# Moving the first layer's input projection (x turned, times W, plus bias) from the end of the adjacency phase into its early blocks

A Trainium2 kernel in raw Bass, reviewed for correctness before it was run.

## The reference

~~~python
import numpy as np
import jax
import jax.numpy as jnp
def _softmax(x, axis=-1):
    return jax.nn.softmax(x, axis=axis)
def _gelu(x):
    return jax.nn.gelu(x, approximate=True)
def _silu(x):
    return jax.nn.silu(x)
def _sigmoid(x):
    return jax.nn.sigmoid(x)
def _layernorm(x, axis=-1, eps=1e-5):
    m = jnp.mean(x, axis=axis, keepdims=True)
    v = jnp.var(x, axis=axis, keepdims=True)
    return (x - m) / jnp.sqrt(v + eps)
def _scatter_add(tgt, idx, src, axis=0):
    return tgt.at[idx].add(src)
def _segment_sum(src, seg, n):
    return jax.ops.segment_sum(src, seg, n)
kernel_name = 'mk_adj_resnorm_d4_adj_128_ca932c'
def setup_inputs(seed: int = 0):
    np.random.seed(seed)
    _w = jnp.asarray
    def _rec_inputs():
        import jax
        import jax.numpy as jnp
        _gk = jax.random.key(seed)
        x = -0.000929 + 1 * jax.random.normal(jax.random.fold_in(_gk, 1), (3327, 128), jnp.float32)
        _a = jax.random.bernoulli(jax.random.fold_in(_gk, 2), 0.00120228, (3327, 3327))
        _a = jnp.logical_or(_a, jnp.swapaxes(_a, -1, -2))
        _a = jnp.logical_or(_a, jnp.eye(3327, dtype=bool))
        _af = _a.astype(jnp.float32)
        _af = _af * jax.random.uniform(jax.random.fold_in(_gk, 3), (3327, 3327), jnp.float32, 0.05, 1)
        adj = _af
        return x, adj
    x, adj = _rec_inputs()
    def _L0_gnn_setup():
        import jax, jax.numpy as jnp
        import numpy as np
        N = 8192
        IN_F = 128
        OUT_F = 128
        key = jax.random.key(seed)
        k1, k2, k3, k4 = jax.random.split(key, 4)
        x = jax.random.normal(k1, (N, IN_F), dtype=jnp.float32)
        adj = jax.random.uniform(k2, (N, N), dtype=jnp.float32)
        lim = 1.0 / np.sqrt(IN_F)
        W = jax.random.uniform(k3, (OUT_F, IN_F), dtype=jnp.float32, minval=-lim, maxval=lim)
        b = jax.random.uniform(k4, (OUT_F,), dtype=jnp.float32, minval=-lim, maxval=lim)
        return {'x': x, 'adj': adj, 'W': W, 'b': b}
    _L0_gnn_all = _L0_gnn_setup()
    _L0_gnn_in = {k: v for k, v in _L0_gnn_all.items() if k in ('W', 'b', )}
    del _L0_gnn_all
    def _L1_gnn_setup():
        import jax, jax.numpy as jnp
        import numpy as np
        N = 1024
        D = 128
        H = 8
        key = jax.random.key(seed)
        ks = jax.random.split(key, 7)
        s = (D * H) ** (-0.5)
        return {'x': jax.random.normal(ks[0], (N, D), dtype=jnp.float32), 'spatial_encoding': jax.random.normal(ks[1], (N, N), dtype=jnp.float32), 'edge_encoding': jax.random.normal(ks[2], (N, N), dtype=jnp.float32), 'Wq': jax.random.normal(ks[3], (D * H, D), dtype=jnp.float32) * s, 'Wk': jax.random.normal(ks[4], (D * H, D), dtype=jnp.float32) * s, 'Wv': jax.random.normal(ks[5], (D * H, D), dtype=jnp.float32) * s, 'Wo': jax.random.normal(ks[6], (D, D * H), dtype=jnp.float32) * s}
    _L1_gnn_all = _L1_gnn_setup()
    _L1_gnn_in = {k: v for k, v in _L1_gnn_all.items() if k in ('Wq', 'Wk', 'Wv', 'Wo', )}
    del _L1_gnn_all
    def _L2_gnn_setup():
        import jax, jax.numpy as jnp
        import numpy as np
        N = 8192
        F = 128
        U = 128
        EDGE_P = 0.002
        def adj_norm(adj):
            a_hat = adj + jnp.eye(adj.shape[0], dtype=adj.dtype)
            d_inv_sqrt = jax.lax.rsqrt(jnp.sum(a_hat, axis=-1))
            return a_hat * d_inv_sqrt[:, None] * d_inv_sqrt[None, :]
        key = jax.random.key(seed)
        k1, k2, k3 = jax.random.split(key, 3)
        a = (jax.random.uniform(k1, (N, N)) < EDGE_P).astype(jnp.float32)
        adj = jnp.maximum(a, a.T)
        x = jax.random.normal(k2, (N, F), dtype=jnp.float32)
        W = jax.random.normal(k3, (F, U), dtype=jnp.float32) * 0.05
        b = jnp.zeros((U,), dtype=jnp.float32)
        return {'x': x, 'adj': adj, 'W': W, 'b': b}
    _L2_gnn_all = _L2_gnn_setup()
    _L2_gnn_in = {k: v for k, v in _L2_gnn_all.items() if k in ('W', 'b', )}
    del _L2_gnn_all
    def _L3_gnn_setup():
        import jax, jax.numpy as jnp
        import numpy as np
        N = 8192
        IN_DIM = 128
        OUT_DIM = 128
        DENSITY = 0.01
        key = jax.random.key(seed)
        kx, ka, kw, ks, kd = jax.random.split(key, 5)
        x = jax.random.normal(kx, (N, IN_DIM), dtype=jnp.float32) * 0.1
        adj_matrix = (jax.random.uniform(ka, (N, N)) < DENSITY).astype(jnp.float32)
        adj_matrix = jnp.maximum(adj_matrix, jnp.eye(N, dtype=jnp.float32))
        weight = jax.random.normal(kw, (OUT_DIM, IN_DIM), dtype=jnp.float32) * 0.05
        att_src = jax.random.normal(ks, (1, OUT_DIM), dtype=jnp.float32) * 0.1
        att_dst = jax.random.normal(kd, (1, OUT_DIM), dtype=jnp.float32) * 0.1
        return {'x': x, 'adj_matrix': adj_matrix, 'weight': weight, 'att_src': att_src, 'att_dst': att_dst}
    _L3_gnn_all = _L3_gnn_setup()
    _L3_gnn_in = {k: v for k, v in _L3_gnn_all.items() if k in ('weight', 'att_src', 'att_dst', )}
    del _L3_gnn_all
    return {
        "x": x,
        "adj": adj,
        "L0_gnn_W": _L0_gnn_in["W"],
        "L0_gnn_b": _L0_gnn_in["b"],
        "L1_gnn_Wq": _L1_gnn_in["Wq"],
        "L1_gnn_Wk": _L1_gnn_in["Wk"],
        "L1_gnn_Wv": _L1_gnn_in["Wv"],
        "L1_gnn_Wo": _L1_gnn_in["Wo"],
        "L2_gnn_W": _L2_gnn_in["W"],
        "L2_gnn_b": _L2_gnn_in["b"],
        "L3_gnn_weight": _L3_gnn_in["weight"],
        "L3_gnn_att_src": _L3_gnn_in["att_src"],
        "L3_gnn_att_dst": _L3_gnn_in["att_dst"],
    }
def reference(x, adj, L0_gnn_W, L0_gnn_b, L1_gnn_Wq, L1_gnn_Wk, L1_gnn_Wv, L1_gnn_Wo, L2_gnn_W, L2_gnn_b, L3_gnn_weight, L3_gnn_att_src, L3_gnn_att_dst):
    import jax
    import jax.numpy as jnp
    def _L0_gnn_ref(x, adj, W, b):
        import jax, jax.numpy as jnp
        import numpy as np
        N = 8192
        IN_F = 128
        OUT_F = 128
        h = x @ W.T + b
        a = adj + jnp.eye(adj.shape[0], dtype=adj.dtype)
        rowsum = a.sum(axis=1)
        r_inv_sqrt = jnp.where(rowsum > 0, rowsum ** (-0.5), 0.0)
        a_norm = a * r_inv_sqrt[:, None] * r_inv_sqrt[None, :]
        return a_norm @ h
    def _L1_gnn_ref(x, spatial_encoding, edge_encoding, Wq, Wk, Wv, Wo):
        import jax, jax.numpy as jnp
        import numpy as np
        N = 1024
        D = 128
        H = 8
        n, d = x.shape
        h = Wq.shape[0] // d
        scale = d ** (-0.5)
        q = (x @ Wq.T).reshape(d, n, h)
        k = (x @ Wk.T).reshape(d, n, h)
        v = (x @ Wv.T).reshape(d, n, h)
        a = jnp.einsum('dnh,dmh->dnm', q, k) * scale
        a = a + spatial_encoding + edge_encoding
        a = jax.nn.softmax(a, axis=2)
        out = jnp.einsum('dnm,dmh->dnh', a, v)
        out = out.reshape(n, h * d)
        return out @ Wo.T
    def _L2_gnn_ref(x, adj, W, b):
        import jax, jax.numpy as jnp
        import numpy as np
        N = 8192
        F = 128
        U = 128
        EDGE_P = 0.002
        def adj_norm(adj):
            a_hat = adj + jnp.eye(adj.shape[0], dtype=adj.dtype)
            d_inv_sqrt = jax.lax.rsqrt(jnp.sum(a_hat, axis=-1))
            return a_hat * d_inv_sqrt[:, None] * d_inv_sqrt[None, :]
        adj_n = adj_norm(adj)
        h = adj_n @ x
        h = h @ W + b
        return jax.nn.relu(h)
    def _L3_gnn_ref(x, adj_matrix, weight, att_src, att_dst):
        import jax, jax.numpy as jnp
        import numpy as np
        N = 8192
        IN_DIM = 128
        OUT_DIM = 128
        DENSITY = 0.01
        H = x @ weight.T
        alpha_src = jnp.sum(H * att_src[0], axis=-1)
        alpha_dst = jnp.sum(H * att_dst[0], axis=-1)
        C = alpha_src[None, :] + alpha_dst[:, None]
        Tau = adj_matrix.T * jnp.exp(jnp.maximum(0.2 * C, C))
        att_weights = Tau / jnp.sum(Tau, axis=1, keepdims=True)
        Z = adj_matrix.T * att_weights @ H
        return Z
    x = _layernorm(x + _L0_gnn_ref(x, adj, L0_gnn_W, L0_gnn_b), axis=-1)
    x = _layernorm(x + _L1_gnn_ref(x, adj, adj, L1_gnn_Wq, L1_gnn_Wk, L1_gnn_Wv, L1_gnn_Wo), axis=-1)
    x = _layernorm(x + _L2_gnn_ref(x, adj, L2_gnn_W, L2_gnn_b), axis=-1)
    x = _layernorm(x + _L3_gnn_ref(x, adj, L3_gnn_weight, L3_gnn_att_src, L3_gnn_att_dst), axis=-1)
    return x
_drawn_inputs = setup_inputs
def setup_inputs(seed=0):
    import zlib
    import numpy as np
    out = dict(_drawn_inputs(seed))
    spreads = {'L2_gnn_b': (0.0, 0.1)}
    factors = {'L1_gnn_Wq': 8.0, 'L1_gnn_Wk': 8.0, 'L1_gnn_Wv': 8.0, 'L1_gnn_Wo': 8.0}
    for name, (base, spread) in spreads.items():
        noise = np.random.default_rng([zlib.crc32(name.encode()), seed]).standard_normal(out[name].shape)
        drawn = base * np.exp(spread * noise) if base else spread * noise
        out[name] = jnp.asarray(drawn.astype(out[name].dtype))
    for name, factor in factors.items():
        out[name] = (out[name] * factor).astype(out[name].dtype)
    return out
~~~

## The kernel before

This version passed the check below.

Parts that the change does not touch are left out, as marked.

~~~python
from contextlib import ExitStack
import concourse.bass as bass
from concourse import mybir
F32 = mybir.dt.float32
F32R = mybir.dt.float32r
ALU = mybir.AluOpType
ACT = mybir.ActivationFunctionType
AX = mybir.AxisListType
P = 128
N = 3327
F = 128
BLOCKS = -(-N // P)
NP = BLOCKS * P
FULL = (BLOCKS - 1) * P
LAST = N - FULL
HALF = BLOCKS // 2
HEADS = 8
BATCHES = 128
QCOLS = HEADS * F
VG = HEADS + 1
SCALE = float(F) ** -0.5
EPS = 1e-5
BANK = 512
SPLITS = 2
PARTS = SPLITS * HEADS
KROWS = SPLITS * PARTS
SCORE_ROWS = KROWS + SPLITS
LOWER = P // 2
GROUPS = NP * P
VROWS = NP + 2
LOAD = 16
PART_BUFS = 3
NAT_BUFS = 4
TURN_BUFS = 3
EDGE_LOADS = 3
TILE_BUFS = 3
ACC_BUFS = 3
O_BUFS = 6
DEN_COLS = 6 * P
LEAK = 0.2
CHUNKS = ((24, 2), (0, 8), (8, 8), (16, 8))
ACROSS = 8
WIDTH = ACROSS * P
SHARE = WIDTH // 4
DVE_SLOTS = 2
ADJ_PARTS = ((0, 6), (6, 13), (13, 19), (19, BLOCKS))
ADJ_SLOTS = BLOCKS + 2
FEW_AT, KEYS_AT = 21, (13, 17)
FINISH_AT = 9
HIGH, BOUND, ADJ_BOUND = 30.0, 40.0, 5.0
ROUND = 1.0001
POOL_BLOCKS = (0, 3, 6, 9, 13, 16, 19, 22)
SETS = ((1, 2), (4, 5), (7, 8), (10, 11, 12), (14, 15), (17, 18), (20, 21), (23, 24, 25))
RING = 4
class Chain:
    def __init__(self, eng, sem):
        self.eng, self.sem, self.n = eng, sem, 0
    def __call__(self, ins):
        self.n += 1
        ins.then_inc(self.sem, 1)
        self.eng.wait_ge(self.sem, self.n)
class Memory:
    def __init__(self, nc, stack):
        self.nc, self.stack, self.used = nc, stack, []
        stack.callback(self.clear)
    def clear(self):
        if self.used:
            self.nc.clear_and_free_semaphores(self.used)
            self.nc.all_engine_barrier()
    def sb(self, name, shape, dt=F32):
        return self.stack.enter_context(self.nc.sbuf_tensor(name, list(shape), dt))
    def sem(self, name):
        self.used.append(self.nc.alloc_semaphore(name))
        return self.used[-1]
    def sems(self, name, n):
        return [self.sem(f"{name}{k}") for k in range(n)]
def bcast(ap, n):
    p, a = ap.shape
    return ap.unsqueeze(2).to_broadcast([p, a, n])
# ... lines 80 to 86 left out
class RowNorm:
# ... lines 88 to 97 left out
    def moments_of(self, nc, link, x, t):
        v, last = nc.vector, self.blocks(t)[-1]
        for i in self.blocks(t):
            ins = v.bn_stats(self.stats[:, i, :], x[:, i, :])
        link(ins)
        for i in self.blocks(t):
            ins = v.bn_aggr(self.moments[:, i, :], self.stats[:, i, :])
        link(ins)
        var = self.moments[:, self.blocks(t)[0]:last + 1, 1:2].rearrange("p i a -> p (i a)")
        v.tensor_scalar(self.columns(self.var, t), var, EPS, None, ALU.add).then_inc(self.var_ready, 1)
    def root(self, nc, act, t):
        act.wait_ge(self.var_ready, t + 1)
        nc.scalar.activation(self.columns(self.rstd, t), self.columns(self.var, t), ACT.Sqrt).then_inc(self.root_ready, 1)
    def scale(self, nc, dve, link, x, t):
        dve.wait_ge(self.root_ready, t + 1)
        inverse_root(nc, link, self.columns(self.rstd, t), self.columns(self.tmp, t), self.columns(self.var, t))
        for i in self.blocks(t):
            ins = nc.vector.tensor_scalar(x[:, i, :], x[:, i, :], self.moments[:, i, 0:1], self.rstd[:, i:i + 1],
                                          ALU.subtract, ALU.mult)
        ins.then_inc(self.normed, 1)
class Layer:
    def __init__(self, mem, name):
        self.w = mem.sb(name + "w", [P, F])
        self.z = mem.sb(name + "z", [P, BLOCKS, F])
        self.tile = [mem.sb(f"{name}tile{b}", [P, BLOCKS, P]) for b in range(TILE_BUFS)]
        self.w_loaded, self.loaded = mem.sem(name + "w_loaded"), mem.sems(name + "loaded", TILE_BUFS)
    def load(self, sp, adj_t, i):
        b = i % TILE_BUFS
        sp.dma_start(self.tile[b][:, :, :].rearrange("p j q -> p (j q)"), adj_t[i].rearrange("p j q -> p (j q)")
                     ).then_inc(self.loaded[b], LOAD)
class Projection:
    def __init__(self, mem):
        self.x_t = mem.sb("qkv_x_t", [P, NP])
        self.x_two = mem.sb("qkv_x_two", [P, BLOCKS // 2, 2, P])
        self.w_t = mem.sb("wqkv_t", [P, 3 * HEADS * P])
def adjacency_phase(nc, keep, x_in, w0, b0, b2, att_src, att_dst, adj, adj_t, o_rows, layer, proj):
    regular = adj[0:FULL].rearrange("(i p) m -> i p m", p=P)
    flat_t = adj_t.rearrange("i p j q -> i p (j q)")
    with ExitStack() as stack:
        mem = Memory(nc, stack)
        nat = [mem.sb(f"nat{b}", [P, NP]) for b in range(NAT_BUFS)]
        tr = [mem.sb(f"tr{b}", [P, NP]) for b in range(TURN_BUFS)]
        x_t, w_t = proj.x_t, proj.w_t[:, 0:F]
        tail = mem.sb("o_tail", [VG, P])
        positive, floor, tmp = (mem.sb("row_" + x, [P, BLOCKS]) for x in ("positive", "floor", "tmp"))
        zeroed, ident_made, x_loaded, kept_loaded = (mem.sem(x) for x in ("zeroed", "ident_made", "x_loaded", "kept_loaded"))
        bias_loaded, x_turned, x_copied = mem.sem("bias_loaded"), mem.sem("g0x_turned"), mem.sem("g0x_copied")
        projected, biased = mem.sem("g0projected"), mem.sem("g0biased")
        degrees, roots = mem.sem("degrees"), mem.sem("roots")
        loaded = mem.sems("adj_loaded", NAT_BUFS)
        padded, last_zeroed, summed = mem.sem("adj_padded"), mem.sem("adj_last_zeroed"), mem.sem("adj_summed")
        turned, copied = mem.sems("half_turned", 2), mem.sems("half_copied", 2)
        stored = mem.sems("adj_stored", TURN_BUFS)
        chain = mem.sem("adj_chain")
        ps = keep.ps
        w_bank = ps[:, 7 * BANK:7 * BANK + F]
        last = (BLOCKS - 1) % NAT_BUFS
        half = 4 * BANK
        block = stack.enter_context(nc.Block())
        def loads_of(i):
            return (i // NAT_BUFS + 1 + (i == BLOCKS - 1)) * LOAD
        @block.sync
        def _(sp):
            def load(i):
                b = i % NAT_BUFS
                if i < BLOCKS - 1:
                    sp.dma_start(nat[b][:, 0:N], regular[i]).then_inc(loaded[b], LOAD)
                else:
                    sp.wait_ge(last_zeroed, 1)
                    sp.dma_start(nat[b][0:112, 0:N], adj[FULL:FULL + 112]).then_inc(loaded[b], LOAD)
                    sp.dma_start(nat[b][112:LAST, 0:N], adj[FULL + 112:N]).then_inc(loaded[b], LOAD)
            def load_setup():
                sp.wait_ge(zeroed, 2)
                sp.dma_start(keep.x[:, 0:BLOCKS - 1, :], x_in[0:FULL].rearrange("(i p) f -> p i f", p=P)
                             ).then_inc(x_loaded, LOAD)
                sp.dma_start(keep.x[0:LAST, BLOCKS - 1, :], x_in[FULL:N]).then_inc(x_loaded, LOAD)
                sp.dma_start(layer.w[:, :], w0).then_inc(layer.w_loaded, LOAD)
                sp.dma_start(keep.bias0[:, :], b0.partition_broadcast(P)).then_inc(bias_loaded, LOAD)
                sp.dma_start(keep.bias2[:, :], b2.partition_broadcast(P)).then_inc(kept_loaded, LOAD)
                sp.dma_start(keep.att_src[:, :], att_src[0].partition_broadcast(P)).then_inc(kept_loaded, LOAD)
                sp.dma_start(keep.att_dst[:, :], att_dst.rearrange("a f -> f a")).then_inc(kept_loaded, LOAD)
                sp.dma_start(o_rows[:, N * P:NP * P], tail[:, :]).then_inc(kept_loaded, LOAD)
            for i in range(NAT_BUFS):
                load(i)
            for i in range(BLOCKS):
                if i == BLOCKS - NAT_BUFS:
                    load_setup()
                if i + NAT_BUFS < BLOCKS:
                    sp.wait_ge(turned[1], i + 1)
                    sp.wait_ge(summed, i + 1)
                    load(i + NAT_BUFS)
                for h in range(2):
                    sp.wait_ge(copied[h], i + 1)
                sp.dma_start(flat_t[i], tr[i % TURN_BUFS][:, :]).then_inc(stored[i % TURN_BUFS], LOAD)
            sp.wait_ge(kept_loaded, 4 * LOAD)
            sp.wait_ge(stored[0], LOAD)
            layer.load(sp, adj_t, 0)
            sp.wait_ge(stored[1], LOAD)
            layer.load(sp, adj_t, 1)
            sp.wait_ge(stored[2], LOAD)
            layer.load(sp, adj_t, 2)
            for b in range(TURN_BUFS):
                sp.wait_ge(stored[b], LOAD * len(range(b, BLOCKS, TURN_BUFS)))
        @block.tensor
        def _(pe):
            pe.wait_ge(ident_made, 2)
            pe.wait_ge(padded, NAT_BUFS)
            for i in range(BLOCKS):
                b = i % NAT_BUFS
                pe.wait_ge(loaded[b], loads_of(i))
                for h in range(2):
                    if i:
                        pe.wait_ge(copied[h], i)
                    for j in range(HALF * h, HALF * (h + 1)):
                        col = half * h + P * (j - HALF * h)
                        ins = nc.tensor.transpose(ps[:, col:col + P], nat[b][:, P * j:P * (j + 1)], keep.ident[:, :])
                    ins.then_inc(turned[h], 1)
            pe.wait_ge(x_loaded, 2 * LOAD)
            pe.wait_ge(layer.w_loaded, LOAD)
            pe.wait_ge(copied[0], BLOCKS)
            pe.wait_ge(copied[1], BLOCKS)
            for i in range(BLOCKS):
                if i == HALF:
                    nc.tensor.transpose(w_bank, layer.w[:, :], keep.ident[:, :]).then_inc(x_turned, 1)
                ins = nc.tensor.transpose(ps[:, P * i:P * (i + 1)], keep.x[:, i, :], keep.ident[:, :])
            ins.then_inc(x_turned, 1)
            pe.wait_ge(x_copied, 3)
            for i in range(BLOCKS):
                ins = nc.tensor.matmul(ps[:, P * i:P * (i + 1)], x_t[:, P * i:P * (i + 1)], w_t, start=True, stop=True)
            ins.then_inc(projected, 1)
        @block.scalar
        def _(act):
            for i in range(BLOCKS):
                b = i % TURN_BUFS
                if i >= TURN_BUFS:
                    act.wait_ge(stored[b], i // TURN_BUFS * LOAD)
                for h in range(2):
                    act.wait_ge(turned[h], i + 1)
                    nc.scalar.activation(tr[b][:, HALF * P * h:HALF * P * (h + 1)], ps[:, half * h:half * h + HALF * P],
                                         ACT.Copy).then_inc(copied[h], 1)
            act.wait_ge(x_turned, 2)
            nc.scalar.activation(x_t[:, 0:half], ps[:, 0:half], ACT.Copy).then_inc(x_copied, 1)
            act.wait_ge(degrees, 1)
            nc.scalar.activation(keep.deg2[:, :], keep.rowsum[:, :], ACT.Sqrt).then_inc(roots, 1)
            act.wait_ge(degrees, 2)
            nc.scalar.activation(keep.deg0[:, :], floor[:, :], ACT.Sqrt).then_inc(roots, 1)
        @block.gpsimd
        def _(pool):
            nc.gpsimd.memset(keep.ident[:, :], 0.0).then_inc(ident_made, 1)
            pool.wait_ge(ident_made, 1)
            nc.gpsimd.affine_select(out=keep.ident[:, :], in_=keep.ident[:, :], compare_op=ALU.not_equal,
                                    fill=1.0, base=0, pattern=[[-1, P]],
                                    channel_multiplier=1).then_inc(ident_made, 1)
        @block.vector
        def _(dve):
            v = nc.vector
            link = Chain(dve, chain)
            v.memset(keep.x[96:P, BLOCKS - 1, :], 0.0).then_inc(zeroed, 1)
            v.memset(tail[:, :], 1.0).then_inc(zeroed, 1)
            v.memset(keep.ones[:, :], 1.0)
            for b in range(NAT_BUFS):
                v.memset(nat[b][:, N:NP], 0.0).then_inc(padded, 1)
            dve.wait_ge(padded, NAT_BUFS)
            for i in range(BLOCKS):
                b = i % NAT_BUFS
                dve.wait_ge(loaded[b], loads_of(i))
                v.reduce_sum(keep.rowsum[:, i:i + 1], nat[b][:, 0:N], AX.X)
                v.tensor_reduce(keep.absmax[:, i:i + 1], nat[b][:, 0:N], axis=AX.X, op=ALU.max,
                                apply_absolute_value=True).then_inc(summed, 1)
                if i == BLOCKS - NAT_BUFS:
                    dve.wait_ge(turned[1], BLOCKS - NAT_BUFS)
                    dve.wait_ge(summed, BLOCKS - NAT_BUFS)
                    v.memset(nat[last][96:P, :], 0.0).then_inc(last_zeroed, 1)
            dve.wait_ge(summed, BLOCKS)
            v.tensor_scalar(keep.rowsum[:, :], keep.rowsum[:, :], 1.0, None, ALU.add).then_inc(degrees, 1)
            dve.wait_ge(degrees, 1)
            link(v.tensor_scalar(positive[:, :], keep.rowsum[:, :], 0.0, None, ALU.is_gt))
            v.tensor_scalar(floor[:, :], keep.rowsum[:, :], 1e-30, None, ALU.max).then_inc(degrees, 1)
            dve.wait_ge(x_turned, 2)
            v.tensor_copy(w_t, w_bank).then_inc(x_copied, 1)
            v.tensor_copy(x_t[:, half:NP], ps[:, half:NP]).then_inc(x_copied, 1)
            dve.wait_ge(projected, 1)
            dve.wait_ge(bias_loaded, LOAD)
            v.tensor_tensor(layer.z[:, :, :], ps[:, 0:NP].rearrange("p (i f) -> p i f", f=F),
                            keep.bias0[:, :].unsqueeze(1).to_broadcast([P, BLOCKS, F]), ALU.add).then_inc(biased, 1)
            dve.wait_ge(roots, 2)
            inverse_root(nc, link, keep.deg2[:, :], tmp[:, :], keep.rowsum[:, :])
            inverse_root(nc, link, keep.deg0[:, :], tmp[:, :], floor[:, :])
            link(v.tensor_tensor(keep.deg0[:, :], keep.deg0[:, :], positive[:, :], ALU.mult))
def first_phase(nc, keep, adj_t, factors, weights, layer, proj):
    x, z, deg = keep.x, layer.z, keep.deg0
    pairs, mid = BLOCKS // 2, BLOCKS // 2
    with ExitStack() as stack:
        mem = Memory(nc, stack)
        w = mem.sb("wqkv", [P, 3, HEADS, F])
        tmp = [mem.sb(f"g0tmp{b}", [P, F]) for b in range(2)]
        factor = [mem.sb(f"g0factor{b}", [P, len(POOL_BLOCKS), P]) for b in range(TILE_BUFS)]
        norm = RowNorm(mem, "g0", 2)
        w_loaded, w_turned, w_copied = mem.sem("wqkv_loaded"), mem.sem("wqkv_turned"), mem.sem("wqkv_copied")
        z_ready, acc_ready, added, done = (mem.sem("g0" + n) for n in ("z_ready", "acc_ready", "added", "done"))
        x_turned, x_copied = mem.sem("g0xn_turned"), mem.sem("g0xn_copied")
        made, kept = mem.sem("g0made"), mem.sems("g0kept", TILE_BUFS)
        chain = mem.sem("g0chain")
        ps = keep.ps
        acc = [ps[:, BANK * b:BANK * b + F] for b in range(ACC_BUFS)]
        x_bank = ps[:, BANK * ACC_BUFS:BANK * ACC_BUFS + 2 * P]
        w_sets = 3 * HEADS * P // BANK
        w_banks = 8 - ACC_BUFS - 1
        first_set = 2
        block = stack.enter_context(nc.Block())
        def w_bank(n):
            at = BANK * (ACC_BUFS + 1 + n % w_banks)
            return ps[:, at:at + BANK]
        @block.sync
        def _(sp):
            def store(k):
                sp.wait_ge(made, 2 * k + 2)
                sp.dma_start(factors[k], factor[k % TILE_BUFS][:, :, :]).then_inc(kept[k % TILE_BUFS], LOAD)
            for n, weight in enumerate(weights):
                sp.dma_start(w[:, n], weight.rearrange("(c h) f -> c h f", h=HEADS)).then_inc(w_loaded, LOAD)
            store(0)
            for i in range(TILE_BUFS, BLOCKS):
                sp.wait_ge(made, 2 * (i - TILE_BUFS) + 2)
                sp.wait_ge(acc_ready, i - TILE_BUFS + 1)
                layer.load(sp, adj_t, i)
                store(i - 2)
            store(BLOCKS - 2)
            store(BLOCKS - 1)
            for b in range(TILE_BUFS):
                sp.wait_ge(kept[b], len(range(b, BLOCKS, TILE_BUFS)) * LOAD)
        @block.tensor
        def _(pe):
            def turn_x(t):
                pe.wait_ge(norm.normed, t + 1)
                if t:
                    pe.wait_ge(x_copied, 2 * t)
                for b in range(2):
                    ins = nc.tensor.transpose(x_bank[:, P * b:P * (b + 1)], x[:, 2 * t + b, :], keep.ident[:, :])
                ins.then_inc(x_turned, 1)
            for i in range(BLOCKS):
                b, t = i % TILE_BUFS, i // 2
                pe.wait_ge(layer.loaded[b], (i // TILE_BUFS + 1) * LOAD)
                if i >= ACC_BUFS:
                    pe.wait_ge(added, i - ACC_BUFS + 1)
# ... lines 342 to 348 left out
                if 0 <= n < w_sets:
                    pe.wait_ge(w_loaded, 3 * LOAD)
                    if n >= w_banks:
                        pe.wait_ge(w_copied, n - w_banks + 1)
# ... lines 353 to 360 left out
        def _(act):
            per = len(POOL_BLOCKS) // 2
            def copy_x(t):
                act.wait_ge(x_turned, t + 1)
                nc.scalar.activation(proj.x_t[:, 2 * P * t:2 * P * (t + 1)], x_bank, ACT.Copy).then_inc(x_copied, 1)
                nc.scalar.activation(proj.x_two[:, t, :, :], x_bank.rearrange("p (r k) -> p k r", k=2), ACT.Copy
                                     ).then_inc(x_copied, 1)
            for i in range(BLOCKS):
                b, t = i % TILE_BUFS, i // 2
                act.wait_ge(layer.loaded[b], (i // TILE_BUFS + 1) * LOAD)
                if i >= TILE_BUFS:
                    act.wait_ge(kept[b], i // TILE_BUFS * LOAD)
                for n in range(2):
                    of = POOL_BLOCKS[per * n]
                    nc.scalar.activation(factor[b][:, per * n:per * (n + 1), :],
                                         layer.tile[b][:, of:of + 3 * per - 2:3, :], ACT.Exp, scale=2.0).then_inc(made, 1)
                n = i - first_set
                if 0 <= n < w_sets:
                    act.wait_ge(w_turned, n + 1)
                    nc.scalar.activation(proj.w_t[:, BANK * n:BANK * (n + 1)], w_bank(n), ACT.Copy).then_inc(w_copied, 1)
                if i % 2:
                    if t >= 1:
# ... lines 383 to 386 left out
        def _(dve):
# ... lines 388 to 393 left out
            for i in range(BLOCKS):
                b, t = i % 2, i // 2
                dve.wait_ge(acc_ready, i + 1)
                if i >= 2:
                    dve.wait_ge(done, i - 1)
                v.tensor_tensor(tmp[b][:, :], acc[i % ACC_BUFS], z[:, i, :], ALU.add).then_inc(added, 1)
                dve.wait_ge(added, i + 1)
                v.scalar_tensor_tensor(out=x[:, i, :], in0=tmp[b][:, :], scalar=deg[:, i:i + 1], in1=x[:, i, :],
                                       op0=ALU.mult, op1=ALU.add).then_inc(done, 1)
                if b:
                    dve.wait_ge(done, i + 1)
                    norm.moments_of(nc, link, x, t)
                    norm.scale(nc, dve, link, x, t)
def projection_phase(nc, keep, proj, parts_of, norms_of, v_ext):
    x_t, w_t = proj.x_t, proj.w_t.rearrange("p (n h c) -> p n h c", n=3, h=HEADS)
    with ExitStack() as stack:
# ... lines 410 to 464 left out
        def _(pe):
            pe.wait_ge(padded, 2)
            for u in range(units):
                for odd in range(2):
# ... lines 469 to 471 left out
                    for c in range(0, QCOLS, BANK):
                        ins = nc.tensor.matmul(slot(n)[:, c:c + BANK], proj.x_two[:, u // 2, odd, :],
                                               w_t[:, u % 2, c // P:(c + BANK) // P, :].rearrange("p h c -> p (h c)"),
                                               start=True, stop=True)
                    ins.then_inc(projected, 1)
                g = v_group_after(u)
                if g is not None:
                    begin, end = v_groups[g]
                    for h in range(HEADS):
                        if HEADS * g + h >= 2:
                            pe.wait_ge(v_copied, HEADS * g + h - 1)
                        nc.tensor.matmul(v_bank(h, end - begin), w_t[:, 2, h, :], x_t[:, begin:end],
                                         start=True, stop=True).then_inc(v_projected, 1)
        @block.scalar
        def _(act):
            act.wait_ge(ones_set, 2)
            for u in range(units):
# ... lines 489 to 491 left out
                for odd in range(2):
                    n = 2 * u + odd
                    act.wait_ge(projected, n + 1)
                    nc.scalar.activation(part(b, 0, odd), by_head(slot(n)), ACT.Copy).then_inc(rounded, 1)
                    if n >= 2:
                        act.wait_ge(normed, n - 1)
# ... lines 498 to 513 left out
        def _(dve):
            v = nc.vector
            v.memset(proj.x_two[:, units // 2 - 1, 1, P - 1:P], 0.0).then_inc(padded, 1)
            v.memset(x_t[:, N:NP], 0.0).then_inc(padded, 1)
            for u in range(units):
                b = u % PART_BUFS
# ... lines 520 to 537 left out
K_LOADS, Q_LOADS = SPLITS, KROWS // HEADS
def row_max_phase(nc, keep, adj, k_parts, q_parts, top, k_rows):
    k_of, q_of = by_batch(k_parts), by_batch(q_parts)
    with ExitStack() as stack:
# ... lines 542 to 574 left out
        def _(pe):
            with pe.Fori(0, BLOCKS) as i:
                with pe.Fori(0, pairs) as t:
                    for b in range(2):
                        pe.wait_ge(loaded[b], (i * pairs + t + 1) * ((K_LOADS + Q_LOADS) * LOAD))
                        for s, (j, n) in enumerate(blocks_of):
                            pe.wait_ge(maxed[s], i * BATCHES + 2 * t + b)
                            nc.tensor.matmul(ps[:, BANK * s:BANK * s + n * P], q_tile[b][:, :].bitcast(F32R),
                                             k_tile[b][:, P * j:P * (j + n)].bitcast(F32R),
                                             start=True, stop=True).then_inc(scored[s], 1)
            for b in range(2):
                pe.wait_ge(topped[b], BLOCKS * pairs)
# ... lines 587 to 593 left out
        def _(act):
            act.wait_ge(padded, 1)
            with act.Fori(0, BLOCKS) as i:
                act.wait_ge(nat_loaded, (i + 1) * (3 * LOAD))
                nc.scalar.activation(nat[:, :], nat[:, :], ACT.Copy, scale=2.0 / SCALE).then_inc(nat_scaled, 1)
        @block.vector
        def _(dve):
# ... lines 601 to 720 left out
def attention_phase(nc, keep, ring, k_tile, pool_blocks, k_parts, q_parts, q_shift, v_ext, o_rows):
# ... lines 722 to 756 left out
    with ExitStack() as stack:
# ... lines 758 to 796 left out
        def _(sp):
# ... lines 798 to 825 left out
            def all_scored(done):
                sp.wait_ge(scores_ready[False], done * n_dve)
                if n_pool:
                    sp.wait_ge(scores_ready[True], done * n_pool)
            def store(c, ready, d, b):
                sp.wait_ge(acc_read, ready)
                for g in range(4):
                    batch, at = (d, CHUNKS[c][0] * P + SHARE * g) if many(c) == 1 else (4 * d + g, CHUNKS[c][0] * P)
                    sp.dma_start(o_of[batch, :, at:at + SHARE], o_tile[b][32 * g:32 * g + VG, :]).then_inc(stored[b], LOAD)
            def next_part(c, part):
                ring.load(sp, c + 1, part, n_pool > 0)
# ... lines 837 to 839 left out
            for part in range(len(ADJ_PARTS)):
                sp.wait_ge(ring.loaded[part], ring.ready(0, part, True))
                if not n_pool:
                    ring.load(sp, 0, part, False)
# ... lines 844 to 966 left out
        def _(act):
            nc.scalar.activation(warm[:, :], keep.ones[:, :], ACT.Exp)
            with act.Fori(0, units_before[-1] // 2) as pair:
                for k in range(units):
                    b, j = divmod(k, BLOCKS)
                    unit = pair * 2 + b
                    if by_pool[j]:
                        act.wait_ge(scores_ready[True], unit * n_pool + (pool_rank[j] + 1))
                        nc.scalar.activation(probs(k), score(j), ACT.Exp, scale=SCALE).then_inc(scores_exped, 1)
                    elif j == sets[set_of[j]][-1]:
# ... lines 977 to 979 left out
        def _(pool):
            if n_pool:
                for c in range(len(CHUNKS)):
                    with pool.Fori(units_before[c] // 2, units_before[c + 1] // 2) as pair:
                        for k in range(units):
                            b, j = divmod(k, BLOCKS)
                            if by_pool[j]:
                                if b == 0 and j in (begin for begin, _ in ADJ_PARTS):
                                    pool.wait_ge(ring.loaded[ring.part_of[j]], ring.ready(c, ring.part_of[j], True))
                                pool.wait_ge(scores_exped, (pair * 2 + b) * n_pool + (pool_rank[j] + 1))
                                nc.gpsimd.tensor_tensor(beside(c, probs(k)), beside(c, probs(k)), adj_of(c, j),
                                                        ALU.mult).then_inc(multiplied, 1)
        @block.vector
        def _(dve):
# ... lines 994 to 999 left out
            for c in range(len(CHUNKS)):
                with dve.Fori(units_before[c] // 2, units_before[c + 1] // 2) as pair:
                    for k in range(units):
# ... lines 1003 to 1007 left out
                        if not by_pool[j]:
                            dve.wait_ge(scores_ready[False], unit * n_dve + (dve_rank[j] + 1))
                            v.scalar_tensor_tensor(
                                out=beside(c, probs(k)), in0=beside(c, score(j)), scalar=SCALE / 2, in1=adj_of(c, j),
                                op0=ALU.mult, op1=ALU.add).then_inc(added, 1)
                        if j == FINISH_AT:
                            finish(1 - b, unit)
# ... lines 1015 to 1032 left out
def output_phase(nc, keep, wo, o_rows, adj_t, w2, second):
# ... lines 1034 to 1036 left out
    with ExitStack() as stack:
# ... lines 1038 to 1055 left out
        def _(sp):
            for i in range(BLOCKS):
                if i == 1:
                    sp.dma_start(w[:, :, :].rearrange("p c h -> p (c h)"), wo).then_inc(w_loaded, LOAD)
                if i == 2:
                    sp.dma_start(second.w[:, :], w2).then_inc(second.w_loaded, LOAD)
                if i >= O_BUFS:
                    sp.wait_ge(turned, i - O_BUFS + 1)
# ... lines 1064 to 1068 left out
        def _(pe):
            def turn_x(t):
                pe.wait_ge(norm.normed, t + 1)
                if t:
                    pe.wait_ge(x_copied, t)
                for b in range(2):
                    ins = nc.tensor.transpose(x_bank[:, P * b:P * (b + 1)], x[:, 2 * t + b, :], keep.ident[:, :])
                ins.then_inc(x_turned, 1)
            def project(t):
                pe.wait_ge(x_copied, t + 1)
                if t:
                    pe.wait_ge(z_ready, t)
                else:
                    pe.wait_ge(second.w_loaded, LOAD)
                for b in range(2):
                    ins = nc.tensor.matmul(xw_bank[:, F * b:F * (b + 1)], x_t[t % 2][:, P * b:P * (b + 1)],
                                           second.w[:, :], start=True, stop=True)
                ins.then_inc(xw_done, 1)
            pe.wait_ge(w_loaded, LOAD)
            for h in range(HEADS):
                ins = nc.tensor.transpose(ps[:, P * h:P * (h + 1)], w[:, :, h], keep.ident[:, :])
            ins.then_inc(w_turned, 1)
            pe.wait_ge(w_copied, 1)
            for t in range(pairs):
                for i in (2 * t, 2 * t + 1):
                    pe.wait_ge(scaled, i + 1)
                    if i >= 2:
                        pe.wait_ge(copied, i - 1)
                    for h in range(HEADS):
                        at = QCOLS * (i % 2) + P * h
                        ins = nc.tensor.transpose(ps[:, at:at + P], o[i % O_BUFS][:, h, :], keep.ident[:, :])
                    ins.then_inc(turned, 1)
                for i in (2 * t, 2 * t + 1):
                    pe.wait_ge(copied, i + 1)
                    if i >= 2:
                        pe.wait_ge(added, i - 1)
                    at = BANK * (4 + i % 2)
                    for h in range(HEADS):
                        ins = nc.tensor.matmul(ps[:, at:at + F], o_t[i % 2][:, h, :], w_t[:, h, :],
                                               start=h == 0, stop=h == HEADS - 1)
                    ins.then_inc(projected, 1)
                if t >= 1:
                    turn_x(t - 1)
# ... lines 1112 to 1117 left out
        def _(act):
            def copy_x(t):
                act.wait_ge(x_turned, t + 1)
                if t >= 2:
                    act.wait_ge(xw_done, t - 1)
                nc.scalar.activation(x_t[t % 2][:, :], x_bank, ACT.Copy).then_inc(x_copied, 1)
            for t in range(pairs):
                for i in (2 * t, 2 * t + 1):
                    act.wait_ge(turned, i + 1)
                    if i >= 2:
                        act.wait_ge(projected, i - 1)
                    nc.scalar.activation(o_t[i % 2][:, :, :].rearrange("p h r -> p (h r)"),
                                         ps[:, QCOLS * (i % 2):QCOLS * (i % 2 + 1)], ACT.Copy).then_inc(copied, 1)
                if t >= 1:
                    copy_x(t - 1)
# ... lines 1133 to 1135 left out
        def _(dve):
            v = nc.vector
            link = Chain(dve, chain)
            def divide(i):
# ... lines 1140 to 1143 left out
                v.tensor_tensor(row[:, 0:HEADS, :], row[:, 0:HEADS, :],
                                inv[i % 2][:, :].unsqueeze(1).to_broadcast([P, HEADS, P]), ALU.mult).then_inc(scaled, 1)
            def scale_z(t):
                dve.wait_ge(xw_done, t + 1)
# ... lines 1148 to 1150 left out
            dve.wait_ge(w_turned, 1)
            v.tensor_copy(w_t[:, :, :].rearrange("p h f -> p (h f)"), ps[:, 0:QCOLS]).then_inc(w_copied, 1)
            divide(1)
            for t in range(pairs):
# ... lines 1155 to 1157 left out
                for i in (2 * t, 2 * t + 1):
                    dve.wait_ge(projected, i + 1)
                    at = BANK * (4 + i % 2)
                    v.tensor_tensor(x[:, i, :], ps[:, at:at + F], x[:, i, :], ALU.add).then_inc(added, 1)
                dve.wait_ge(added, 2 * t + 2)
                norm.moments_of(nc, link, x, t)
# ... lines 1164 to 1168 left out
def second_phase(nc, keep, adj_t, adj, w3, second, edge):
    x, deg, bias = keep.x, keep.deg2, keep.bias2
    pairs = BLOCKS // 2
    with ExitStack() as stack:
# ... lines 1173 to 1189 left out
        def _(sp):
            sp.dma_start(edge.w[:, :], w3).then_inc(edge.w_loaded, LOAD)
            for i in range(TILE_BUFS, BLOCKS):
                sp.wait_ge(acc_ready, i - TILE_BUFS + 1)
# ... lines 1194 to 1197 left out
        def _(pe):
            def turn_x(t):
                pe.wait_ge(norm.normed, t + 1)
                if t:
                    pe.wait_ge(x_copied, t)
                for b in range(2):
                    ins = nc.tensor.transpose(x_bank[:, P * b:P * (b + 1)], x[:, 2 * t + b, :], keep.ident[:, :])
                ins.then_inc(x_turned, 1)
            def project(t):
                pe.wait_ge(x_copied, t + 1)
                if t:
                    pe.wait_ge(h_copied, 2 * t)
                for b in range(2):
                    nc.tensor.matmul(h_bank[:, F * b:F * (b + 1)], x_t[t % 2][:, P * b:P * (b + 1)], edge.w_t[:, :],
                                     start=True, stop=True)
                nc.tensor.matmul(dst_bank, edge.by_dst[:, :], x_t[t % 2][:, :], start=True, stop=True).then_inc(h_done, 1)
            for i in range(BLOCKS):
                b, t = i % TILE_BUFS, i // 2
# ... lines 1216 to 1222 left out
                if i == 0:
                    pe.wait_ge(edge.w_loaded, LOAD)
                    nc.tensor.transpose(w_bank, edge.w[:, :], keep.ident[:, :]).then_inc(w_turned, 1)
                elif i == 1:
                    pe.wait_ge(att_set, 1)
                    pe.wait_ge(w_copied, 1)
                    nc.tensor.matmul(w_bank, edge.w[:, :], edge.att[:, :], start=True, stop=True).then_inc(by_dst_done, 1)
                elif i == 3:
                    pe.wait_ge(by_dst_copied, 1)
# ... lines 1232 to 1239 left out
        def _(act):
            def copy_x(t):
                act.wait_ge(x_turned, t + 1)
                if t >= 2:
                    act.wait_ge(h_done, t - 1)
                nc.scalar.activation(x_t[t % 2][:, :], x_bank, ACT.Copy).then_inc(x_copied, 1)
            def copy_h(t):
                act.wait_ge(h_done, t + 1)
                nc.scalar.activation(edge.h[:, 2 * t:2 * t + 2, :].rearrange("p i f -> p (i f)"), h_bank, ACT.Copy
                                     ).then_inc(h_copied, 1)
                nc.scalar.activation(edge.dst[:, 2 * P * t:2 * P * (t + 1)], dst_bank, ACT.Copy).then_inc(h_copied, 1)
            for t in range(pairs):
                if t >= 1:
# ... lines 1253 to 1260 left out
        def _(dve):
            v = nc.vector
            link = Chain(dve, chain)
            def sum_src(t):
                dve.wait_ge(h_copied, 2 * t + 2)
                v.tensor_tensor(by_src[t % 2][:, :, :], edge.h[:, 2 * t:2 * t + 2, :],
                                keep.att_src[:, :].unsqueeze(1).to_broadcast([P, 2, F]), ALU.mult).then_inc(by_src_set, 1)
                dve.wait_ge(by_src_set, t + 1)
                v.reduce_sum(edge.src[:, 2 * t:2 * t + 2], by_src[t % 2][:, :, :], AX.X).then_inc(src_summed, 1)
# ... lines 1270 to 1431 left out
class Kept:
    def __init__(self, mem):
        self.ps = mem.stack.enter_context(mem.nc.psum_tensor("ps", [P, 8 * BANK], F32))
# ... lines 1435 to 1441 left out
def program(nc, x, adj, w0, b0, wq, wk, wv, wo, w2, b2, w3, att_src, att_dst, out):
    def scratch(name, shape, dt=F32):
        return nc.dram_tensor(name, shape, dt).ap()
# ... lines 1445 to 1483 left out
INPUTS = ("x", "adj", "L0_gnn_W", "L0_gnn_b", "L1_gnn_Wq", "L1_gnn_Wk", "L1_gnn_Wv", "L1_gnn_Wo", "L2_gnn_W",
          "L2_gnn_b", "L3_gnn_weight", "L3_gnn_att_src", "L3_gnn_att_dst")
def kernel(**inputs):
# ... lines 1487 to 1491 left out
    for name in INPUTS:
        a = np.ascontiguousarray(inputs[name])
        arrays["in_" + name] = a
        args.append(nc.dram_tensor("in_" + name, a.shape, mybir.dt.from_np(a.dtype), kind="ExternalInput").ap())
    args.append(nc.dram_tensor("out", (N, F), F32, kind="ExternalOutput").ap())
# ... lines 1497 to 1500 left out
~~~

## The change

The adjacency phase streams 26 row blocks of `adj` through SBUF, transposes them and stores the result, and formerly computed `x @ W.T + b` only after the last block. The change loads x, W and the biases right after the first four adjacency loads and runs the projection on TensorE and ScalarE before block `SETUP_AT = 3`, in the same two PSUM halves that the adjacency transposes use. ScalarE now makes every PSUM copy of the projection and VectorE adds the bias in SBUF at block 6. The projection then overlaps the streaming instead of forming a serial tail.

~~~diff
--- before.py
+++ after.py
@@ -30,8 +30,9 @@
 VROWS = NP + 2
 LOAD = 16
 PART_BUFS = 3
 NAT_BUFS = 4
+SETUP_AT = 3
 TURN_BUFS = 3
 EDGE_LOADS = 3
 TILE_BUFS = 3
 ACC_BUFS = 3
@@ -141,17 +142,17 @@
         tail = mem.sb("o_tail", [VG, P])
         positive, floor, tmp = (mem.sb("row_" + x, [P, BLOCKS]) for x in ("positive", "floor", "tmp"))
         zeroed, ident_made, x_loaded, kept_loaded = (mem.sem(x) for x in ("zeroed", "ident_made", "x_loaded", "kept_loaded"))
         bias_loaded, x_turned, x_copied = mem.sem("bias_loaded"), mem.sem("g0x_turned"), mem.sem("g0x_copied")
-        projected, biased = mem.sem("g0projected"), mem.sem("g0biased")
+        projected, z_copied = mem.sem("g0projected"), mem.sem("g0z_copied")
         degrees, roots = mem.sem("degrees"), mem.sem("roots")
         loaded = mem.sems("adj_loaded", NAT_BUFS)
         padded, last_zeroed, summed = mem.sem("adj_padded"), mem.sem("adj_last_zeroed"), mem.sem("adj_summed")
         turned, copied = mem.sems("half_turned", 2), mem.sems("half_copied", 2)
         stored = mem.sems("adj_stored", TURN_BUFS)
         chain = mem.sem("adj_chain")
         ps = keep.ps
-        w_bank = ps[:, 7 * BANK:7 * BANK + F]
+        w_bank = ps[:, HALF * P:HALF * P + F]
         last = (BLOCKS - 1) % NAT_BUFS
         half = 4 * BANK
         block = stack.enter_context(nc.Block())
         def loads_of(i):
@@ -178,11 +179,10 @@
                 sp.dma_start(keep.att_dst[:, :], att_dst.rearrange("a f -> f a")).then_inc(kept_loaded, LOAD)
                 sp.dma_start(o_rows[:, N * P:NP * P], tail[:, :]).then_inc(kept_loaded, LOAD)
             for i in range(NAT_BUFS):
                 load(i)
+            load_setup()
             for i in range(BLOCKS):
-                if i == BLOCKS - NAT_BUFS:
-                    load_setup()
                 if i + NAT_BUFS < BLOCKS:
                     sp.wait_ge(turned[1], i + 1)
                     sp.wait_ge(summed, i + 1)
                     load(i + NAT_BUFS)
@@ -199,45 +199,64 @@
             for b in range(TURN_BUFS):
                 sp.wait_ge(stored[b], LOAD * len(range(b, BLOCKS, TURN_BUFS)))
         @block.tensor
         def _(pe):
+            def project_x():
+                pe.wait_ge(x_loaded, 2 * LOAD)
+                pe.wait_ge(layer.w_loaded, LOAD)
+                for h in range(2):
+                    pe.wait_ge(copied[h], SETUP_AT)
+                    if h == 0:
+                        nc.tensor.transpose(w_bank, layer.w[:, :], keep.ident[:, :])
+                    for j in range(HALF):
+                        at = half * h + P * j
+                        ins = nc.tensor.transpose(ps[:, at:at + P], keep.x[:, HALF * h + j, :], keep.ident[:, :])
+                    ins.then_inc(x_turned, 1)
+                for h in range(2):
+                    pe.wait_ge(x_copied, 3)
+                    for j in range(HALF):
+                        at, i = half * h + P * j, HALF * h + j
+                        ins = nc.tensor.matmul(ps[:, at:at + P], x_t[:, P * i:P * (i + 1)], w_t, start=True, stop=True)
+                    ins.then_inc(projected, 1)
             pe.wait_ge(ident_made, 2)
             pe.wait_ge(padded, NAT_BUFS)
             for i in range(BLOCKS):
                 b = i % NAT_BUFS
+                if i == SETUP_AT:
+                    project_x()
                 pe.wait_ge(loaded[b], loads_of(i))
                 for h in range(2):
                     if i:
                         pe.wait_ge(copied[h], i)
+                    if i == SETUP_AT:
+                        pe.wait_ge(z_copied, h + 1)
                     for j in range(HALF * h, HALF * (h + 1)):
                         col = half * h + P * (j - HALF * h)
                         ins = nc.tensor.transpose(ps[:, col:col + P], nat[b][:, P * j:P * (j + 1)], keep.ident[:, :])
                     ins.then_inc(turned[h], 1)
-            pe.wait_ge(x_loaded, 2 * LOAD)
-            pe.wait_ge(layer.w_loaded, LOAD)
-            pe.wait_ge(copied[0], BLOCKS)
-            pe.wait_ge(copied[1], BLOCKS)
-            for i in range(BLOCKS):
-                if i == HALF:
-                    nc.tensor.transpose(w_bank, layer.w[:, :], keep.ident[:, :]).then_inc(x_turned, 1)
-                ins = nc.tensor.transpose(ps[:, P * i:P * (i + 1)], keep.x[:, i, :], keep.ident[:, :])
-            ins.then_inc(x_turned, 1)
-            pe.wait_ge(x_copied, 3)
-            for i in range(BLOCKS):
-                ins = nc.tensor.matmul(ps[:, P * i:P * (i + 1)], x_t[:, P * i:P * (i + 1)], w_t, start=True, stop=True)
-            ins.then_inc(projected, 1)
         @block.scalar
         def _(act):
+            def copy_x():
+                for h in range(2):
+                    act.wait_ge(x_turned, h + 1)
+                    nc.scalar.activation(x_t[:, HALF * P * h:HALF * P * (h + 1)], ps[:, half * h:half * h + HALF * P],
+                                         ACT.Copy).then_inc(x_copied, 1)
+                    if h == 0:
+                        nc.scalar.activation(w_t, w_bank, ACT.Copy).then_inc(x_copied, 1)
+                for h in range(2):
+                    act.wait_ge(projected, h + 1)
+                    nc.scalar.activation(layer.z[:, HALF * h:HALF * (h + 1), :].rearrange("p i f -> p (i f)"),
+                                         ps[:, half * h:half * h + HALF * P], ACT.Copy).then_inc(z_copied, 1)
             for i in range(BLOCKS):
                 b = i % TURN_BUFS
+                if i == SETUP_AT:
+                    copy_x()
                 if i >= TURN_BUFS:
                     act.wait_ge(stored[b], i // TURN_BUFS * LOAD)
                 for h in range(2):
                     act.wait_ge(turned[h], i + 1)
                     nc.scalar.activation(tr[b][:, HALF * P * h:HALF * P * (h + 1)], ps[:, half * h:half * h + HALF * P],
                                          ACT.Copy).then_inc(copied[h], 1)
-            act.wait_ge(x_turned, 2)
-            nc.scalar.activation(x_t[:, 0:half], ps[:, 0:half], ACT.Copy).then_inc(x_copied, 1)
             act.wait_ge(degrees, 1)
             nc.scalar.activation(keep.deg2[:, :], keep.rowsum[:, :], ACT.Sqrt).then_inc(roots, 1)
             act.wait_ge(degrees, 2)
             nc.scalar.activation(keep.deg0[:, :], floor[:, :], ACT.Sqrt).then_inc(roots, 1)
@@ -263,8 +282,13 @@
                 dve.wait_ge(loaded[b], loads_of(i))
                 v.reduce_sum(keep.rowsum[:, i:i + 1], nat[b][:, 0:N], AX.X)
                 v.tensor_reduce(keep.absmax[:, i:i + 1], nat[b][:, 0:N], axis=AX.X, op=ALU.max,
                                 apply_absolute_value=True).then_inc(summed, 1)
+                if i == 2 * SETUP_AT:
+                    dve.wait_ge(z_copied, 2)
+                    dve.wait_ge(bias_loaded, LOAD)
+                    v.tensor_tensor(layer.z[:, :, :], layer.z[:, :, :],
+                                    keep.bias0[:, :].unsqueeze(1).to_broadcast([P, BLOCKS, F]), ALU.add)
                 if i == BLOCKS - NAT_BUFS:
                     dve.wait_ge(turned[1], BLOCKS - NAT_BUFS)
                     dve.wait_ge(summed, BLOCKS - NAT_BUFS)
                     v.memset(nat[last][96:P, :], 0.0).then_inc(last_zeroed, 1)
@@ -272,15 +296,8 @@
             v.tensor_scalar(keep.rowsum[:, :], keep.rowsum[:, :], 1.0, None, ALU.add).then_inc(degrees, 1)
             dve.wait_ge(degrees, 1)
             link(v.tensor_scalar(positive[:, :], keep.rowsum[:, :], 0.0, None, ALU.is_gt))
             v.tensor_scalar(floor[:, :], keep.rowsum[:, :], 1e-30, None, ALU.max).then_inc(degrees, 1)
-            dve.wait_ge(x_turned, 2)
-            v.tensor_copy(w_t, w_bank).then_inc(x_copied, 1)
-            v.tensor_copy(x_t[:, half:NP], ps[:, half:NP]).then_inc(x_copied, 1)
-            dve.wait_ge(projected, 1)
-            dve.wait_ge(bias_loaded, LOAD)
-            v.tensor_tensor(layer.z[:, :, :], ps[:, 0:NP].rearrange("p (i f) -> p i f", f=F),
-                            keep.bias0[:, :].unsqueeze(1).to_broadcast([P, BLOCKS, F]), ALU.add).then_inc(biased, 1)
             dve.wait_ge(roots, 2)
             inverse_root(nc, link, keep.deg2[:, :], tmp[:, :], keep.rowsum[:, :])
             inverse_root(nc, link, keep.deg0[:, :], tmp[:, :], floor[:, :])
             link(v.tensor_tensor(keep.deg0[:, :], keep.deg0[:, :], positive[:, :], ALU.mult))
~~~

## The check

The check is the build for the chip, then a run in the instruction-level simulator with its race detector on. The run must end, and the outputs must be finite and agree with the reference within bounds. The ways it can end:

A. it passes
B. a data race: two accesses to the same memory (SBUF, PSUM or DRAM) that nothing orders, a PSUM bank conflict among them
C. a semaphore race: a wait that different increments can meet, or an increment or clear that is not ordered with a wait and can change what the wait sees
D. deadlock or hang: instructions wait on each other for ever, whether the build finds the cycle, the simulator stops, or the run times out
E. NaN or inf turns up in an output or on the way
F. wrong values: finite, but they differ from the reference by more than the check allows
G. a read of memory that was never written or still holds another tile's data, or an access out of bounds
H. the build refuses the kernel: no space, an operand or instruction that the hardware rules do not allow, or a check of the builder such as low-precision accumulation
I. the chip stops the program with an error

## The review, before the run

The main risk is PSUM. The projection now borrows both halves in the middle of the stream, so every hand-over has to be guarded.

**PSUM halves.** `half` is 2048 and `HALF * P` is 1664. Half 0 is columns 0–1663 (banks 0–3) and half 1 is 2048–3711 (banks 4–7). `w_bank` is now 1664–1791, in bank 3 beside block 12 of x.
- Adjacency block 2 to x transposes: `pe.wait_ge(copied[h], SETUP_AT)` holds each half until ScalarE has read blocks 0–2. While ScalarE still reads half 1 of block 2, TensorE writes only banks 0–3.
- x transposes to copies: ScalarE waits for `x_turned` 1 before reading half 0 and `w_bank`. The W transpose has no increment of its own, but it precedes the incrementing transpose on TensorE, whose matmuls complete in order. Meanwhile TensorE writes banks 4–7.
- Copies to projection matmuls: `pe.wait_ge(x_copied, 3)` covers both x copies and the W copy, all made by ScalarE in order. Bank 3 is therefore free when matmul 12 writes it.
- Projection to z copies: `projected` reaches 1 and then 2. While ScalarE copies half 0, TensorE writes half 1.
- z copies to block 3: `pe.wait_ge(z_copied, h + 1)` precedes the transposes into half h. Without it `copied[h] >= 3` would already hold, so this line is essential, and it is there.

VectorE no longer touches PSUM in this phase.

**Written bits.** The transpose of x block 12 can clear the bits of `w_bank` in the shared bank, but not the data. Nothing accumulates, and every matmul has `start=True`. Four transposes already share a bank in the older code.

**Counts.** `x_turned` gets 2, `x_copied` 3, `projected` 2 and `z_copied` 2. Each has one incrementing engine, and the highest wait equals the total. `turned` is raised only by adjacency blocks, so SP's `turned[1] >= i + 1` and VectorE's wait for 22 keep their meaning. `x_loaded` has two DMAs and a wait for 32. `kept_loaded` has four and a wait for 64. `biased` is gone and nothing refers to it.

**Deadlock.** SP issues `load_setup()` after four loads that wait for nothing. Its only wait is `zeroed >= 2`, met by VectorE's first two memsets.
- TensorE at block 3 needs those DMAs and `copied` at 3. ScalarE reaches `copy_x()` after copying block 2 and before it waits on `stored[0]`.
- ScalarE then waits only on `x_turned` and `projected`, which TensorE raises before it needs block 3.
- VectorE at `i == 2 * SETUP_AT` waits for `z_copied` 2. Nothing in the projection waits for `summed` of block 6, so there is no cycle.
- The last-block path (`last_zeroed`, VectorE at 22, SP at 21) is unchanged.

**SBUF.** `keep.x` is zeroed in rows 96–127 of block 25 before the load, through `zeroed`. `nat`, `tr`, `layer` and `proj` are all live at once, as before, so early use aliases nothing. `x_t` and `w_t` have no earlier reader. `layer.z` is written by ScalarE over blocks 0–12 and 13–25, so VectorE's add reads no unwritten element. The add is in place with identical patterns, which the residual update already does, and `bias_loaded` guards the bias.

The add has no increment. Later VectorE instructions do signal, none of them touches z, and the visible use of z is in the next phase.

**Layout.** x block `HALF * h + j` goes to PSUM column `half * h + P * j`, then to `x_t` column `P * (HALF * h + j)`. The matmul reads `P * i` with the same i, and its result lands in `layer.z[:, i, :]`. Row 127 of block 25 is zero in x and becomes the bias, as before.

**Numerics.** The same fp32 products and the same fp32 bias add, with one extra fp32 copy.

Least trusted is the re-entry into the adjacency loop at block 3, with `w_bank` sharing bank 3. The three waits quoted above close it.

A 93%, B 2%, C 1%, D 1%, E 0.5%, F 1%, G 0.5%, H 0.5%, I 0.5%.
Forecast: A.

## The result

The version passed the check. It also gave the right result on a Trainium2 chip.

## Which parts matter

Each of these was run through the same check:

- the change without its part at lines 215 to 239 (from `pe.wait_ge(x_loaded, 2 * LOAD)`) of the kernel before: deadlocked ("DeadlockException: Deadlock detected! / simulate(): machine quiescent with 42 timeline(s) still parked — deadlock: /   core 0 I-1112: parked on SemWait { wait: SyncWait { sync_type: semaphore, id: 122, ant_name: Some("half_turned0"), wait_mode: sem_ge_imm, wait_value: Some(4), wait_reg: None }, receive_overhead_ns: 8 }")

## Why

The version passes because every hand-over that the early projection adds to the adjacency stream is covered by a wait, and each wait is met by work placed earlier in the stream.

**The exchange between TensorE and ScalarE.** TensorE calls `project_x()` before the transposes of block 3. There it raises `x_turned` twice and then stops at `pe.wait_ge(x_copied, 3)`. ScalarE calls `copy_x()` at the same trip, after the copies of blocks 0 to 2 and before any wait for block 3. It makes exactly three `x_copied` increments: two halves of x and W.

The run with a part left out decides this point. Lines 215 to 239 hold the removal of TensorE's old tail, the definition and call of `copy_x()`, and the removal of ScalarE's old tail copy. With that part of the change left out, ScalarE keeps its old order.
- In code order, TensorE's holding wait, `x_copied` 3, stands before its block 3 transposes.
- ScalarE's block 3 wait, `act.wait_ge(turned[h], i + 1)`, stands inside its loop. Its only remaining `x_copied` increment stands after the loop.
- ScalarE therefore waits for TensorE's block 3, while TensorE waits for three `x_copied` increments. The only one left in that program is on the copy that ScalarE never reaches, since VectorE's two are removed by another part of the change.

The message shows `half_turned0` at `wait_value: Some(4)`, and only ScalarE waits on that semaphore, with i = 3. That TensorE is parked on `x_copied` follows from the code, as one timeline of the 42 is printed.

**The early load.** `load_setup()` now follows the first four loads and waits only for `zeroed`. Left at `i == BLOCKS - NAT_BUFS` (trip 22), it would have closed another cycle. TensorE would wait for `x_loaded` before block 3, while SP at trip 3 would wait for `turned[1]` 4 and never reach trip 22. Not run.

**The PSUM halves.** `pe.wait_ge(copied[h], SETUP_AT)` keeps the x transposes off a half until block 2 has been copied out. On the way back, `copied[h]` at 3 already holds. Only `pe.wait_ge(z_copied, h + 1)` keeps block 3 from overwriting projected values that ScalarE is still reading. Without it the likely failure is a race or wrong z; not run. While ScalarE works on one half, TensorE works on the other four banks.

**The place of W.** The old projection packed x densely into columns 0 to 3327, so column 3584 was free. The new layout puts half 1 at 2048 to 3711, and block 25 occupies 3584 to 3711, exactly the old `w_bank`. Left there, W would be overwritten by block 25's transpose, which nothing orders after ScalarE's copy of W, and it would be written while half 1 might still be in use. Column 1664 lies after half 0's last block, inside bank 3, and ScalarE copies it before the matmuls start. The slip was not run.

**The bias.** VectorE adds it in SBUF after `dve.wait_ge(z_copied, 2)` and `dve.wait_ge(bias_loaded, LOAD)`, so it reads a fully written z. Trip 6 is not needed for safety. The projection needs only blocks 0 to 2, whose loads do not wait for `summed`.

**Not settled.** The run tests the missing ScalarE half, not the individual PSUM guards. The first use of z in the next phase is left out above. The add carries no increment; the pass reports no race there.

## On a chip

The Trainium skill's page "PSUM — Partial Sum Buffer" says that two engines in one bank and quadrant at once raise an error on the chip and can corrupt data, and that the written bits persist from earlier kernels. Here the code keeps the engines on separate halves and uses `start=True` for each projection matmul. This version also gave the right result on a Trainium2 chip, though how many runs that covers is not shown.

## The review in hindsight

The forecast was right. The deciding step was the deadlock trace: "ScalarE reaches `copy_x()` after copying block 2 and before it waits on `stored[0]`", followed by the remark that TensorE raises `x_turned` and `projected` "before it needs block 3". The run without ScalarE's part deadlocks at exactly that exchange.

The review also saw that `copied[h] >= 3` would already hold at re-entry, so that the `z_copied` wait is essential. That is a sound reading of the counts, though no run tested it.

One gap is real but harmless. It checked the new `w_bank` for safety without asking why it had to move. The half layout puts x block 25 at columns 3584 to 3711, the old place of W, so leaving that line alone would have been a fault.

## What to carry to other kernels

When a block of work moves from the tail of a pipelined loop into its middle, check that every engine reaches its share before any of its own waits that depend on that share: producer, copier and loader. Moving TensorE's share while ScalarE kept its old order gave a deadlock at the trip of the insertion. Check too that the wait which guards the borrowed PSUM on re-entry is a new one, because the loop's old count may already be met.
